# A change to a kernel

A Trainium2 kernel in raw Bass. Each change is traced through the code before it is run; then its result is given, and at the end why.

## The inputs

From the reference program:

~~~python
kernel_name = 'mk_xattn_ffn_d2_seqx_r4_952b55'
~~~

The reference program's inputs, by name, type and shape:

~~~text
x: float32 [8, 256, 256]
ctx_1024: float32 [8, 256, 256]
L0_ffn_w_gate: float32 [768, 256]
L0_ffn_w_up: float32 [768, 256]
L0_ffn_w_down: float32 [256, 768]
L1_xattn_Wq: float32 [256, 256]
L1_xattn_bq: float32 [256]
L1_xattn_Wk: float32 [256, 256]
L1_xattn_bk: float32 [256]
L1_xattn_Wv: float32 [256, 256]
L1_xattn_bv: float32 [256]
L1_xattn_Wo: float32 [256, 256]
L1_xattn_bo: float32 [256]
L1_ffn_W1: float32 [8, 256, 512]
L1_ffn_b1: float32 [8, 512]
L1_ffn_W2: float32 [8, 512, 256]
L1_ffn_b2: float32 [8, 256]
L1_ffn_Wr: float32 [256, 8]
L1_ffn_br: float32 [8]
~~~

## The kernel

This version passes the check below. Parts that the changes do not touch are left out, as marked.

~~~python
from contextlib import ExitStack
import concourse.bass as bass
from concourse import mybir
F32 = mybir.dt.float32
BF16 = mybir.dt.bfloat16
I32 = mybir.dt.int32
ALU = mybir.AluOpType
ACT = mybir.ActivationFunctionType
AX = mybir.AxisListType
RED = bass.bass_isa.ReduceOp
ds = bass.ds
P = 128
EPS = 1e-5
MASKED = -1e18
BIG = 1e18
class Count:
    def __init__(self, eng, sem):
        self.eng, self.sem, self.base, self.n = eng, sem, 0, 0
    def mark(self, ins):
        ins.then_inc(self.sem, 1)
        self.n += 1
        return self.base + self.n
    def wait(self):
        self.eng.wait_ge(self.sem, self.base + self.n)
    def enter(self, i, first, per):
        self.start = self.base + self.n
        self.base, self.n, self.per = self.start + (i - first) * per, 0, per
    def leave(self, times):
        assert self.n == self.per, self.n
        self.base, self.n = self.start + times * self.per, 0
class Steps:
    def __init__(self):
        self.base, self.n = 0, 0
# ... lines 34 to 40 left out
        self.base, self.n, self.per = self.start + i * per, 0, per
    def leave(self, times):
        assert self.n == self.per, self.n
        self.base, self.n = self.start + times * self.per, 0
def wait(eng, sem, value):
    if isinstance(value, int) and value <= 0:
        return
    eng.wait_ge(sem, value)
def build(nc, A, out):
    x, ctx_in = A["x"], A["ctx_1024"]
    B, S, D = x.shape
    T = B * S // P
    N = B * S
    H, HD = 16, D // 16
    KD = D // P
    F0 = A["L0_ffn_w_gate"].shape[0]
    KF = F0 // P
    QB = 32
# ... lines 59 to 64 left out
    with es:
        def sb(name, shape, dt=F32):
            return es.enter_context(nc.sbuf_tensor(name, shape, dt))
        def sem(name):
            return es.enter_context(nc.semaphore(name))
# ... lines 70 to 72 left out
        PS = es.enter_context(nc.psum_tensor("PS", [P, 8, 512], F32))
# ... lines 74 to 76 left out
        small = sb("small", [P, 5 * H * H])
# ... lines 78 to 99 left out
        w_in = sem("w_in")
        wa_in = sem("wa_in")
        dve_step = sem("dve_step")
        var_ready = sem("var_ready")
# ... lines 104 to 107 left out
        NS, NC = 4, 4
        ST = P * NC
        NJ = P // 8
        NBLK = NS * NJ
        NMAC = NBLK // 4
        NU = NS * 4
        ROWS = 6 * HD + 8 + H + 1
# ... lines 115 to 117 left out
        qst, kst = [[arena[:, (2 * o + par) * H * ST // 2:(2 * o + par + 1) * H * ST // 2].bitcast(BF16)
# ... lines 119 to 121 left out
        rawg = arena[:, a0:a0 + KD * F0].rearrange("p (f i) -> p f i", f=KF)
        rawu = arena[:, a0 + KD * F0:a0 + 2 * KD * F0].rearrange("p (f i) -> p f i", f=KF)
        rawd = arena[:, a0 + 2 * KD * F0:a0 + 3 * KD * F0].rearrange("p (o i) -> p o i", o=KD)
# ... lines 125 to 132 left out
        def split_words(words):
            return words.bitcast(BF16).rearrange("p (h a d) -> p h a d", h=H, a=6)
        part_buf = [split_words(wspace[:, 768 * k:768 * k + 768]) for k in range(4)]
        rest_buf = [wspace[:, 3072 + D * k:3072 + D * k + D].rearrange("p (h d) -> p h d", h=H) for k in range(4)]
        zq = [wspace[:, 4096 + D * k:4096 + D * k + D] for k in range(2)]
        sig = sb("sig", [P, 4, CH])
        work = sb("work", [P, 4 * KF * P])
        pt_more = sb("pt_more", [P, 4, S // P, S])
        prob = [sig[:, k, :] for k in range(4)]
# ... lines 142 to 147 stand in the diff
        val = [work[:, 2048 + 512 * k:2560 + 512 * k].rearrange("p (g v) -> p g v", v=QB) for k in range(2)]
# ... lines 149 to 155 stand in the diff
        negt0 = sb("negt0", [96, 2, P], BF16)
        shift = sb("shift", [P, T])
        shift_ready = sem("shift_ready")
# ... lines 159 to 165 stand in the diff
        m_ready, l_ready = sem("m_ready"), sem("l_ready")
        m2_ready, k_ready, k_step = sem("m2_ready"), sem("k_ready"), sem("k_step")
        half0_ready, half1_ready = sem("half0_ready"), sem("half1_ready")
        a_scores, a_max, a_neg, a_turned, a_negt = (
            sem("a_scores"), sem("a_max"), sem("a_neg"), sem("a_turned"), sem("a_negt"))
# ... lines 171 to 182 left out
        FIRST_UNITS = 8
        MAIN_Q = [u for u in range(FIRST_UNITS, 8 * NS) if u % 2]
# ... lines 185 to 199 stand in the diff
        def wide(v, n):
            return v.unsqueeze(2).broadcast_to((P, H, n, HD))
# ... lines 202 to 229 stand in the diff
                BANK7.append(("back", 4 * BACK_AT[i][0] + BACK_AT[i][1]))
        def before_on(bank, kind, k):
            n = bank.index((kind, k))
            return bank[n - 1] if n else (("half0", "half1")[bank is BANK7], FIRST_UNITS - 1)
# ... lines 234 to 262 left out
        HP = S // P
# ... lines 264 to 284 left out
        on = om[1].rearrange("p a b -> p (a b)")[:, 0:512].rearrange("p (h d) -> p h d", h=HP)
        oT = ok[0].rearrange("p a b -> p (a b)")[:, 0:512].rearrange("p (k n) -> p k n", k=KD)
        yo = ok[1].rearrange("p a b -> p (a b)")[:, 0:512].rearrange("p (h d) -> p h d", h=HP)
        select_row = sb("select_row", [96, H, P], BF16)
# ... lines 289 to 325 left out
        EARLY = T - 2 * HP
# ... lines 327 to 332 left out
        LAG = 4
# ... lines 334 to 348 left out
        def parts(w, name):
            first, n, step = (QPOS, KPOS)[w][name]
# ... lines 351 to 368 left out
        before = sb("before", [P, P])
# ... lines 370 to 379 left out
        first = sb("first", [P, T])
# ... lines 381 to 413 left out
        def turned_copy(copy, par, m, k):
            return copy(stackT[par][m // 4][:, 4 * (m % 4):4 * (m % 4) + 4, :].rearrange("p h n -> p (h n)"),
                        side[k][0:NP6, :].bitcast(BF16))
        @block.gpsimd
# ... lines 418 to 441 stand in the diff
                g.wait()
            g.mark(pool.affine_select(out=comb[:, HD:HD + 1], in_=comb[:, HD:HD + 1], compare_op=ALU.not_equal,
                                      fill=1.0, base=-(ROWS - 1), pattern=[[0, 1]], channel_multiplier=1))
            g.mark(pool.memset(magic[:], MAGIC))
            for k in range(2):
                g.mark(pool.affine_select(out=select_pat[:], in_=select_pat[:], compare_op=ALU.not_equal, fill=1.0,
                                          base=-32 * k, pattern=[[-1, H]], channel_multiplier=1))
                g.wait()
            pool.nop(nofuse=True).then_inc(pat_ready, 1)
            def query_mid(u):
                pool.wait_ge(r_ready, nth(u) + 1)
                pool.tensor_copy(part(u, "mid"), wide(rest_buf[slot(u)], 2)).then_inc(m2_ready, 1)
# ... lines 454 to 459 left out
            g.mark(pool.affine_select(out=before[:], in_=before[:], compare_op=ALU.is_ge, fill=0.0, base=-1,
                                      pattern=[[1, P]], channel_multiplier=-1))
# ... lines 462 to 471 left out
            def weight_chunk(k):
                if k == 0:
                    pool.wait_ge(scale_set, 1)
                chunk = raw[:, GC * k:GC * k + GC, :]
                each = [v[:, GC * k:GC * k + GC].unsqueeze(2).broadcast_to((P, GC, QB)) for v in (winv, wscale)]
                wq.mark(pool.tensor_tensor(chunk, chunk, each[0], ALU.mult))
                wq.wait()
                wq.mark(pool.tensor_scalar(chunk, chunk, MAGIC, 1.0, ALU.add, ALU.mult))
                wq.wait()
                wq.mark(pool.tensor_scalar(chunk, chunk, -MAGIC, 1.0, ALU.add, ALU.mult))
                wq.wait()
                pool.tensor_tensor(chunk, chunk, each[1], ALU.mult).then_inc(w_ready, 1)
            ks = Count(pool, k_step)
            def key_parts0(u):
# ... lines 486 to 492 stand in the diff
                ks.mark(pool.tensor_tensor(rest_, src, part(u, "high")[:, :, 0, :], ALU.subtract))
                ks.wait()
                ks.mark(pool.tensor_copy(part(u, "mid"), wide(rest_, 2)))
# ... lines 496 to 508 stand in the diff
                                          RED.absmax).then_inc(gall_ready, 1)
            all_max(0, 0)
            all_max(1, 1)
            def gate_int(cc, f, u):
                pool.wait_ge(gm_ready, u + 1)
                apart(pool)
                pool.tensor_scalar(gq[f], gq[f], -MAGIC, 1.0, ALU.add, ALU.mult).then_inc(gk_ready, 1)
            def sixteen(f, u):
# ... lines 517 to 519 left out
                pool.tensor_scalar(sg, sg, 65536.0, MAGIC, ALU.mult, ALU.add).then_inc(pool_step, 1)
                pool.wait_ge(pool_step, u + 1)
                apart(pool)
                pool.tensor_scalar(sg, sg, -MAGIC, 1.0, ALU.add, ALU.mult).then_inc(n_ready, 1)
# ... lines 524 to 550 left out
            steps = Steps(), Steps()
# ... lines 552 to 593 left out
        @block.sync
        def _(sp):
# ... lines 596 to 614 stand in the diff
                sp.dma_start(bqk[:, k, :], A["L1_xattn_" + name].partition_broadcast(P)).then_inc(b_in, 16)
            for k, name in enumerate(("bv", "bo")):
                sp.dma_start(bvo[:, k, :], A["L1_xattn_" + name].partition_broadcast(P)).then_inc(b_in, 16)
            sp.dma_start(Wr[:], A["L1_ffn_Wr"].rearrange("(k p) e -> p k e", p=P)).then_inc(b_in, 16)
            sp.dma_start(brB[:], A["L1_ffn_br"].partition_broadcast(P)).then_inc(b_in, 16)
            sp.wait_ge(zero_set, 1)
# ... lines 621 to 623 left out
            def load_ctx(b, par):
                if not (isinstance(b, int) and b < 2):
                    sp.wait_ge(pe7, ctx_turned(b - 2))
                sp.dma_start(ct[par], ctx_dram[:, ds(HP * b, HP), :]).then_inc(ct_in[par], 16)
            sp.wait_ge(x2_done, T)
# ... lines 629 to 632 left out
            sp.dma_start(W1, w1_dram).then_inc(e_in, 16)
            sp.dma_start(W2, w2_dram).then_inc(e_in, 16)
# ... lines 635 to 668 left out
        def _(act):
            def first_deviation(k, a, b):
                act.wait_ge(var_ready, k)
                act.activation(rstd[:, a:b], var[:, a:b], ACT.Sqrt).then_inc(sd_ready, 1)
            def z_of(u):
# ... lines 674 to 680 stand in the diff
                   .then_inc(zq_ready, 1)
# ... lines 682 to 688 stand in the diff
                    act.wait_ge(c_in[sn], 16)
                src = zq[k % 2] if o else C[:, NC * sn + k, :]
                act.copy(part(u, "high"), wide(src.rearrange("p (h d) -> p h d", h=H), 3)).then_inc(h_ready, 1)
            def mid0(u):
                act.wait_ge(r_ready, nth(u) + 1)
                act.copy(part(u, "mid"), wide(rest_buf[slot(u)], 2)).then_inc(m_ready, 1)
            def take_half0(u):
                sn = u // 8
                act.wait_ge(turn_done, 2 * turn(u) + 1)
                wait(act, a_second, NJ * (sn - 1))
                wait(act, v_done, 4 * (sn - 1))
                act.copy(half_stack(u, 0), half_psum(u, 0)).then_inc(half0_ready, 1)
            def exp(b):
                act.wait_ge(a_second, b + 1)
                wait(act, a_weighed, b - 3)
                act.activation(prob[b % 4], PS[:, 2 + b % 2, :], ACT.Exp, scale=float(HD) ** -0.5).then_inc(a_exp, 1)
            def take_values(m):
                act.wait_ge(v_done, m + 1)
                wait(act, a_weighed, 4 * (m - 1))
                act.copy(val[m % 2].rearrange("p g v -> p (g v)"), PS[:, 6, :]).then_inc(v_ready, 1)
# ... lines 709 to 715 stand in the diff
                act.copy(weight_group(n), PS[:, 6, :]).then_inc(wt_copied, 1)
            for u in (0, 2, 4, 6):
                high0(u)
            first_deviation(1, 0, 4)
# ... lines 720 to 727 left out
            take_half0(0)
            z_of(5)
            high0(5)
# ... lines 731 to 759 stand in the diff
                act.copy(zT[:, :, h * 2 * P:(h + 1) * 2 * P],
# ... lines 761 to 809 left out
            product(0, 1)
# ... lines 811 to 817 stand in the diff
            def side_step(step, v, par):
                k = BANK[step]
                n = steps[k].next()
                if step == "turn z":
                    act.wait_ge(pe6, n)
                    act.copy(zTb, side[0].rearrange("p (k n) -> p k n", k=KD)).then_inc(ev6, 1)
                elif step == "turn ctx":
                    act.wait_ge(pe7, n)
                    act.copy(cTb, side[1].rearrange("p (k n) -> p k n", k=KD)).then_inc(ev7, 1)
                elif step == "turn out":
                    act.wait_ge(pe7, n)
                    act.copy(oT, side[1].rearrange("p (k n) -> p k n", k=KD)).then_inc(ev7, 1)
                elif step.startswith("rows"):
                    act.wait_ge(pe7, n)
                    act.copy(zr[int(step[5:]) % 2], side[1].rearrange("p (k n) -> p k n", k=KD)).then_inc(ev7, 1)
                elif step.startswith("parts") and k == 1:
                    act.wait_ge(pe7, n)
                    turned_copy(act.copy, par, int(step[6:]), 1).then_inc(ev7, 1)
            def high_parts(h):
                act.wait_ge(ev6, steps[0].now())
                act.wait_ge(ev7, steps[1].now())
                act.copy(parts(0, "high")[:, H * h:H * (h + 1)], qkf[:, 0, h].rearrange("p (j d) -> p j d", d=HD)
                         .unsqueeze(2).broadcast_to((P, H, 3, HD))).then_inc(high_ready, 1)
            def mid_parts(v):
                act.wait_ge(rest_ready, 2 * v + 1)
                act.copy(parts(0, "mid"), rest[:, 0:512].rearrange("p (j d) -> p j d", d=HD)
                         .unsqueeze(2).broadcast_to((P, HP * H, 2, HD))).then_inc(mid_ready, 1)
            def deviation(k, a=0, b=T):
                act.wait_ge(var_ready, k)
                act.activation(rstd[:, a:b], var[:, a:b], ACT.Sqrt).then_inc(sd_ready, 1)
            def exp(b, h):
# ... lines 849 to 851 left out
                act.activation(PT[h % NPT], st_bank[h % 2], ACT.Exp, scale=float(HD) ** -0.5).then_inc(e_done, 1)
            def take_half(b, half):
                act.wait_ge(pv_done, H * b + 8 * (half + 1))
                act.copy(OT[:, 2 * half:2 * half + 2, :].rearrange("p g n -> p (g n)"), PS[:, 4 + half, :])\
                   .then_inc(ot_ready, 1)
            def round_(v, par, before=True, after=True):
                for h in range(H):
                    b, _, hb = lagged(v, par, h, LAG)
                    if h == 4 and before:
                        take_half(v - 1, 1)
# ... lines 862 to 868 stand in the diff
                        high_parts(h - 3)
# ... lines 870 to 873 left out
            for step in FIRST:
                side_step(step, 0, 0)
                if step == "project 1":
                    for h in range(HP):
                        high_parts(h)
                    act.copy(parts(1, "high"), qkf[:, 1].rearrange("p h (j d) -> p (h j) d", d=HD).unsqueeze(2)
                             .broadcast_to((P, HP * H, 3, HD))).then_inc(k_high, 1)
                    mid_parts(0)
                    act.wait_ge(rest_ready, 2)
                    act.copy(parts(1, "mid"), rest[:, 512:1024].rearrange("p (j d) -> p j d", d=HD)
                             .unsqueeze(2).broadcast_to((P, HP * H, 2, HD))).then_inc(k_mid, 1)
            round_(0, 0, before=False)
            with act.Fori(0, B // 2 - 1) as i:
# ... lines 887 to 890 left out
                for k in range(2):
                    steps[k].leave(B // 2 - 1)
            round_(B - 1, 1, after=False)
            for h in range(H - LAG, H):
                exp(B - 1, h)
# ... lines 896 to 902 stand in the diff
                act.wait_ge(et_done, j + 1)
                wait(act, h_done, j - 1)
                act.copy(ezT[par], PS[:, par, 0:D].rearrange("p (k n) -> p k n", k=KD)).then_inc(et_copied, 1)
# ... lines 906 to 922 left out
        def _(dve):
            st = Count(dve, dve_step)
            def norm_stats(k, a=0, b=T):
                st.wait()
                mean_, tmp_, var_, rstd_ = mean[:, a:b], tmp[:, a:b], var[:, a:b], rstd[:, a:b]
                st.mark(dve.tensor_tensor(mean_, stats[:, a:b, 1], stats[:, a:b, 4], ALU.add))
                st.mark(dve.tensor_tensor(tmp_, stats[:, a:b, 1], stats[:, a:b, 4], ALU.subtract))
                st.mark(dve.tensor_tensor(var_, stats[:, a:b, 2], stats[:, a:b, 5], ALU.add))
                st.wait()
                st.mark(dve.tensor_tensor(tmp_, tmp_, tmp_, ALU.mult))
                st.mark(dve.tensor_scalar(mean_, mean_, 0.5, None, ALU.mult))
                st.mark(dve.tensor_scalar(var_, var_, 1.0 / D, EPS, ALU.mult, ALU.add))
                st.wait()
                dve.scalar_tensor_tensor(out=var_, in0=tmp_, scalar=0.25, in1=var_, op0=ALU.mult,
                                         op1=ALU.add).then_inc(var_ready, 1)
                dve.wait_ge(sd_ready, k)
                st.mark(dve.reciprocal(rstd_, rstd_))
                st.wait()
                st.mark(dve.tensor_tensor(tmp_, rstd_, rstd_, ALU.mult))
                st.wait()
                st.mark(dve.tensor_tensor(tmp_, tmp_, var_, ALU.mult))
                st.wait()
                st.mark(dve.tensor_scalar(tmp_, tmp_, -0.5, 1.5, ALU.mult, ALU.add))
                st.wait()
                st.mark(dve.tensor_tensor(rstd_, rstd_, tmp_, ALU.mult))
                st.wait()
# ... lines 949 to 962 left out
            st.mark(dve.transpose(ramp_t[:, 0:QB], ramp[:, 0:QB]))
            st.wait()
            st.mark(dve.tensor_tensor(ramp_t[:, QB:QB + 1], ramp_t[:, 0:1], ramp_t[:, QB:QB + 1], ALU.add))
            st.wait()
# ... lines 967 to 972 stand in the diff
                        first_bn(t)
                norm_stats(k, a, b)
                dve.scalar_tensor_tensor(out=shift[:, a:b], in0=mean[:, a:b], scalar=-1.0, in1=rstd[:, a:b],
                                         op0=ALU.mult, op1=ALU.mult).then_inc(shift_ready, 1)
            def first_bn(t):
                if t % 4 == 0:
                    dve.wait_ge(x_in[t // 4], 16)
                st.mark(dve.bn_stats(stats[:, t, :], X[:, t, :]))
            def rest_of(u):
                sn, k, o = split(u)
                dve.wait_ge(h_ready, nth(u) + 1)
                src = zq[k % 2] if o else C[:, NC * sn + k, :]
                dve.tensor_tensor(rest_buf[slot(u)], src.rearrange("p (h d) -> p h d", h=H), part(u, "high")[:, :, 0, :],
                                  ALU.subtract).then_inc(r_ready, 1)
            def low(u):
                if u % 2 == 0:
                    dve.wait_ge(m_ready, nth(u) + 1)
                else:
                    dve.wait_ge(m2_ready, u // 2 + 1)
                dve.wait_ge(r_ready, nth(u) + 1)
                dve.tensor_tensor(part(u, "low")[:, :, 0, :], rest_buf[slot(u)], part(u, "mid")[:, :, 0, :], ALU.subtract)\
                   .then_inc(l_ready, 1)
            def take_half1(u):
                sn = u // 8
                dve.wait_ge(turn_done, 2 * turn(u) + 2)
                wait(dve, a_second, NJ * (sn - 1))
                wait(dve, v_done, 4 * (sn - 1))
                dve.tensor_copy(half_stack(u, 1), half_psum(u, 1)).then_inc(half1_ready, 1)
# ... lines 1001 to 1014 left out
            def take_back(sn, qq):
                k = 4 * sn + qq
                dve.wait_ge(back_done, k + 1)
                o = PS[:, back_bank(sn, qq), :].rearrange("p (i c v) -> p i c v", i=4, c=NC)
                den_ = sums[:].rearrange("p (i c) -> p i c", i=4)
                st.mark(dve.reciprocal(den_, o[:, :, :, HD]))
                st.wait()
                dve.tensor_tensor(turned_out, o[:, :, :, 0:HD], den_.unsqueeze(3).broadcast_to((P, 4, NC, HD)), ALU.mult)                   .then_inc(back_ready, 1)
                dve.wait_ge(back_ready, k + 1)
                xq = X[:, NC * sn:NC * sn + NC, 64 * qq:64 * qq + 64].rearrange("p c (i d) -> p i c d", i=4)
                dve.tensor_tensor(xq, xq, turned_out, ALU.add).then_inc(x1_ready, 1)
            def bn(t):
                dve.wait_ge(x1_ready, 4 * (t // NC + 1))
# ... lines 1028 to 1036 left out
            low(6)
            take_half1(0)
            rest_of(3)
            low(1)
# ... lines 1041 to 1081 stand in the diff
                    st.wait()
# ... lines 1083 to 1092 stand in the diff
                bn(t)
            for qq in range(4):
# ... lines 1095 to 1101 stand in the diff
                    dve.wait_ge(z_ready, t + 1)
                    st.mark(dve.tensor_reduce(amax[:, 0, t // 4:t // 4 + 1], Zall[:, t - 3:t + 1, :], AX.XY, ALU.max,
                                              apply_absolute_value=True))
            st.wait()
            def quant_scale(k, slot, n, factor=None):
                dve.tensor_reduce(gmax[:, slot:slot + 1], amax[:, slot, 0:n], AX.X, ALU.max).then_inc(amax_ready, 1)
# ... lines 1108 to 1146 left out
            def up_step(cc, f, u, before=True):
                late = cc if f > 2 else cc - 1, (f - 3) % KF, u - 3
# ... lines 1149 to 1204 left out
            def product_int(i, par):
# ... lines 1206 to 1208 left out
                dve.tensor_scalar(ok[par], om[par], MAGIC, None, ALU.subtract).then_inc(ok_ready, 1)
            def residual(t, par):
                dve.wait_ge(down_done, t + 1)
                dve.scalar_tensor_tensor(out=x_tile(t), in0=PS[:, 6 + par, 0:D], scalar=qs[:, 8:9], in1=x_tile(t),
                                         op0=ALU.mult, op1=ALU.add).then_inc(x2_done, 1)
# ... lines 1214 to 1218 left out
            with dve.Fori(1, T // 2) as i:
# ... lines 1220 to 1222 left out
                product_int(i, 1)
                residual(2 * i, 0)
# ... lines 1225 to 1231 stand in the diff
            def zs(b):
                wait(dve, pe6, steps[0].now())
# ... lines 1234 to 1281 left out
            def rest_parts(v, w):
                dve.wait_ge(high_ready, HP * (v + 1)) if w == 0 else dve.wait_ge(k_high, v + 1)
                dve.tensor_tensor(both[:, 32 * w:32 * w + 32, :], qkf[:, w].rearrange("p h (j d) -> p (h j) d", d=HD),
                                  stack[:, w, :, 2, :], ALU.subtract).then_inc(rest_ready, 1)
            def low_parts(v, w):
                dve.wait_ge((mid_ready, k_mid)[w], v + 1)
                dve.wait_ge(rest_ready, 2 * v + 1 + w)
                dve.tensor_tensor(parts(w, "low")[:, :, 0, :], both[:, 32 * w:32 * w + 32, :],
                                  stack[:, w, :, 5, :], ALU.subtract).then_inc(low_ready, 1)
# ... lines 1291 to 1293 left out
            def max_parts(v, g):
# ... lines 1295 to 1299 left out
                dve.tensor_tensor(part[1], m, part[0], ALU.subtract).then_inc(neg_ready, 1)
            def route_row(t):
                normalise(t, Z[:, t, :]).then_inc(zr_ready, 1)
            def round_(v, par, before=True, after=True):
                for h in range(H):
                    row_max(v, h)
# ... lines 1306 to 1312 stand in the diff
                    if h % LAG == LAG - 1:
                        max_parts(v, g)
                    todo = planned(h, before, after)
                    first = len(todo) - 1 if h % LAG == LAG - 1 else len(todo)
                    first = max(first, 0)
# ... lines 1318 to 1337 left out
            with dve.Fori(0, B // 2 - 1) as i:
# ... lines 1339 to 1344 left out
                for k in range(2):
                    steps[k].leave(B // 2 - 1)
# ... lines 1347 to 1353 stand in the diff
                side_step(step, 0, 0)
            dve.wait_ge(ev6, steps[0].now())
# ... lines 1356 to 1366 left out
            dve.tensor_tensor(onehot, iota_e[:].unsqueeze(1).broadcast_to((P, T, E)),
                              first[:].unsqueeze(2).broadcast_to((P, T, E)), ALU.is_equal).then_inc(onehot_ready, 1)
# ... lines 1369 to 1478 left out
        def _(pe):
            def bank_free(bank, kind, k):
                kind, k = before_on(bank, kind, k)
                if kind == "half0":
                    pe.wait_ge(half0_ready, k + 1)
                elif kind == "half1":
                    pe.wait_ge(half1_ready, k + 1)
                elif kind == "values":
# ... lines 1487 to 1492 stand in the diff
                bank_free(BANK6, "weights", n)
                if n == 0:
# ... lines 1495 to 1500 left out
            def prepare(u):
                if u < FIRST_UNITS or u % 2:
                    pe.wait_ge(l_ready, nth(u) + 1)
                else:
# ... lines 1505 to 1511 stand in the diff
                    for h in range(8):
                        ins = pe.transpose(bank[:, P * h:P * h + P],
                                           part_buf[slot(u)][:, 8 * half + h].rearrange("p a d -> p (a d)"), identb[:])
                    ins.then_inc(turn_done, 1)
            def where(b):
                return b // NJ, b // NJ % 2, b % NJ
            def scores(b):
                sn, par, j = where(b)
                if j == 0:
# ... lines 1521 to 1539 stand in the diff
                        ins = pe.matmul(PS[:, 6, QB * (4 * k + c):QB * (4 * k + c) + QB], group(kst[par], c, j),
                                        comb[0:ROWS, :], start=True, stop=True)
                ins.then_inc(v_done, 1)
            def scores_less_max(b):
# ... lines 1544 to 1549 stand in the diff
                    dst = PS[:, 2 + b % 2, P * c:P * c + P]
                    pe.matmul(dst, group(kst[par], c, j), group(qst[par], c, j), start=True, stop=False)
                    ins = pe.matmul(dst, select_row[:, 4 * (b % 4) + c, :], negt0[:, m % 2, :], start=False, stop=True)
# ... lines 1553 to 1564 left out
            def turn_back(sn, qq):
                if sn < NS - 1:
                    bank_free(BANK7, "back", 4 * sn + qq)
                elif qq == 1:
                    pe.wait_ge(wt_copied, len(WEIGHTS_AT))
                else:
                    pe.wait_ge(back_ready, 4 * sn + (qq - 1 if qq else 0))
                pe.wait_ge(out_ready, 4 * (sn + 1))
                by_head = out_t[sn % 2].rearrange("p (n q) -> p q n", q=H)
                for k in range(4):
# ... lines 1575 to 1584 stand in the diff
                if 0 <= i - S2_LAG < NBLK:
                    scores_less_max(i - S2_LAG)
                if i % 4 == 0 and 4 <= i <= NBLK:
# ... lines 1588 to 1640 left out
            steps = Steps(), Steps()
# ... lines 1642 to 1742 left out
            def round_(v, par, loads, before=True, after=True):
                for h in range(H):
# ... lines 1745 to 1750 left out
                    first = 1 if h == LAG - 1 else len(todo)
# ... lines 1752 to 1859 left out
~~~

## The check

Each version is built for the chip and then run in the instruction-level simulator with its race detector on. The run must end, and the outputs must be finite and agree with the reference within bounds. A version can fail by a data race, a semaphore race, a deadlock, NaN or inf, wrong values, a read of memory that it has not written, or a refusal by the build. The simulator fills memory that was never written with NaN and refuses most reads of bytes that still belong to an earlier tile. The race detector takes semaphore waits and drains, with what follows from them, as order. Queue order serves between TensorE's matmuls and transposes, except in the row-tile case below; on another engine it does not order a compute instruction's write after an earlier compute instruction's read, whatever the distance. It also counts as data races, when nothing orders them, two engines on one PSUM bank and 32-partition quadrant, reads included; two matmuls from different row tiles of one tiling mode into one bank and quadrant; and two Pool instructions in which different Q7 cores both read or both write the same 16 partitions, the cores being counted from each operand's start partition. A wait on an engine's compute instruction covers its earlier compute instructions. Most reads of SBUF or PSUM bytes last written under another tensor's name are refused, padding included.

## Change 1, to the kernel above

~~~diff
--- before.py
+++ after.py
@@ -142,6 +142,10 @@
         for more in (sig[:].rearrange("p a b -> p (a b)"), pt_more[:].rearrange("p a b c -> p (a b c)")):
             part_buf += [split_words(more[:, 768 * k:768 * k + 768]) for k in range(2)]
             rest_buf += [more[:, 1536 + D * k:1536 + D * k + D].rearrange("p (h d) -> p h d", h=H) for k in range(2)]
+        for k in range(2):
+            at = 1024 * k
+            part_buf.append(split_words(work[:, at:at + 768]))
+            rest_buf.append(work[:, at + 768:at + 1024].rearrange("p (h d) -> p h d", h=H))
         ramp, ramp_t = work[:, 2048:2048 + P], work[:, 2048 + P:2048 + P + 33]
         select_pat = sb("select_pat", [96, H], BF16)
         mask_src = [work[P - QB:P, 1024 * o:1024 * o + 1024].bitcast(BF16) for o in range(2)]
@@ -149,7 +153,7 @@
         out_t = [pt_more[:].rearrange("p a b c -> p (a b c)"), zflat[:, 0:4 * ST]]
         sums = sb("sums", [P, 16])
         turned_out = small[:, 0:256].rearrange("p (i c d) -> p i c d", i=4, c=NC)
-        mask_pat = sb("mask_pat", [P, 2, 8, H], BF16)
+        mask_pat = sb("mask_pat", [P, 2, H, 8], BF16)
         comb = sb("comb", [P, QB], BF16)
         neg0 = sb("neg0", [P, 2, 16])
         nst0 = sb("nst0", [P, 2, 96], BF16)
@@ -159,7 +163,7 @@
         pat_ready = sem("pat_ready")
         mask_ready = sem("mask_ready")
         ident_ready, select_ready = sem("ident_ready"), sem("select_ready")
-        mask_in = sem("mask_in")
+        mask_in = [sem(f"mask_in{k}") for k in range(2)]
         zq_ready = sem("zq_ready")
         turn_done = sem("turn_done")
         h_ready, r_ready = sem("h_ready"), sem("r_ready")
@@ -185,15 +189,17 @@
         MAIN_K = [u for u in range(FIRST_UNITS, 8 * NS) if u % 2 == 0]
         QPOS = {"high": (0, 3, 2), "mid": (3, 2, 2), "low": (1, 1, 1)}
         KPOS = {"high": (1, 3, 1), "mid": (0, 2, 5), "low": (4, 1, 1)}
-        START = [0, 2, 4, 6, 1, 3, 5, 7]
+        ORDER = [0, 2, 4, 6, 1, 3, 5, 7]
         def turn(u):
-            return START.index(u) if u < FIRST_UNITS else u
+            return 8 * (u // 8) + ORDER.index(u % 8)
         def nth(u):
-            return START.index(u) if u < FIRST_UNITS else FIRST_UNITS + MAIN_Q.index(u)
+            return ORDER.index(u) if u < FIRST_UNITS else FIRST_UNITS + MAIN_Q.index(u)
         def slot(u):
-            return u if u < FIRST_UNITS else u % 4
+            if u < FIRST_UNITS or u % 2 == 0:
+                return u if u < FIRST_UNITS else u % 4
+            return (1, 3, 8, 9)[u // 2 % 4]
         def last_user(u):
-            return u - 8 if u < 12 else u - 4
+            return u - 8 if u < 12 or u % 2 else u - 4
         def part(u, name):
             first, n, step = (KPOS, QPOS)[u % 2][name]
             return part_buf[slot(u)][:, :, first:first + step * (n - 1) + 1:step, :]
@@ -202,28 +208,33 @@
         def half_bank(u, half):
             return 2 * (turn(u) % 4) + half if u < FIRST_UNITS else 6 + half
         def half_psum(u, half):
-            return PS[0:6 * HD, half_bank(u, half), :].bitcast(BF16).rearrange("p (h n) -> p n h", h=8)
+            return PS[0:6 * HD, half_bank(u, half), :].bitcast(BF16).rearrange("p (h j n) -> p j h n", h=8, n=8)
         def half_stack(u, half):
             sn, k, o = split(u)
-            return (kst, qst)[o][sn % 2][0:6 * HD, k, :].rearrange("p (n h) -> p n h", h=H)[:, :, 8 * half:8 * half + 8]
-        NEGB0 = PS[0:96, 1, 0:P // 2].bitcast(BF16)
+            return (kst, qst)[o][sn % 2][0:6 * HD, k, :].rearrange("p (j h n) -> p j h n", h=H, n=8)[:, :, 8 * half:8 * half + 8]
+        NEGB0 = PS[0:96, 7, 0:P // 2].bitcast(BF16)
         def back_bank(sn, qq):
             return 7 if sn < NS - 1 else 7 - qq % 2
-        UNIT_AT = {NJ * (u // 8 - 1) + (5, 6, 7, 9, 10, 11, 13, 14)[u % 8]: u for u in range(FIRST_UNITS, 8 * NS)}
-        Z_AT = {i - 4: u for i, u in UNIT_AT.items() if u % 2}
-        H_AT = {i - 3: u for i, u in UNIT_AT.items() if u % 2}
-        L_AT = {i - 1: u for i, u in UNIT_AT.items() if u % 2}
+        def at(*steps):
+            order = [ORDER[k] for k in range(8)][8 - len(steps):]
+            return {NJ * (sn - 1) + i: 8 * sn + u for sn in range(1, NS) for i, u in zip(steps, order)}
+        UNIT_AT = at(5, 6, 8, 9, 10, 12, 13, 14)
+        Z_AT, H_AT = at(4, 5, 7, 8), at(5, 6, 8, 9)
+        R_AT, L_AT = at(6, 7, 9, 10), at(8, 9, 11, 12)
         BACK_AT = {NJ * (sn + 2) + qq: (sn, qq) for sn in range(NS - 1) for qq in range(4)}
         BN_AT = {NJ * (sn + 2) + 4 + k: NC * sn + k for sn in range(NS - 2) for k in range(NC)}
         WEIGHTS_AT = {i: n for n, i in enumerate([i for i in range(NJ * 3, NBLK + 1) if i % 4 != 3])}
-        NORM_AT, SCALE_AT = 8, 13
+        NORM_AT, SCALE_AT, SELECT_AT = 3, 18, 1
+        AMAX_AT = {7: 0, 11: 1, 15: 2, 17: 3}
         BANK6, BANK7 = [], []
         for i in range(NBLK + PV_LAG):
             if i % 4 == 3 and i < NBLK:
                 BANK6.append(("values", i // 4))
+            if i % 4 == 0 and 4 <= i <= NBLK:
+                BANK7.append(("max", i // 4 - 1))
             if i in UNIT_AT:
-                BANK6.append(("half0", UNIT_AT[i]))
-                BANK7.append(("half1", UNIT_AT[i]))
+                BANK6.append(("half0", turn(UNIT_AT[i])))
+                BANK7.append(("half1", turn(UNIT_AT[i])))
             if i in WEIGHTS_AT:
                 BANK6.append(("weights", WEIGHTS_AT[i]))
             if i in BACK_AT:
@@ -418,24 +429,8 @@
         def _(pool):
             g = Count(pool, pool_setup)
             g.mark(pool.memset(select_pat[:], 0.0))
-            g.mark(pool.memset(mask_pat[:, 0], 0.0))
-            g.mark(pool.memset(mask_pat[:, 1], 1.0))
             g.mark(pool.memset(comb[:], 0.0))
             g.wait()
-            M0 = 6 * HD
-            mq, mk = mask_pat[:, 0], mask_pat[:, 1]
-            g.mark(pool.affine_select(out=mq, in_=mq, compare_op=ALU.not_equal, fill=-BIG, base=-M0,
-                                      pattern=[[-1, 8], [0, H]], channel_multiplier=1))
-            g.mark(pool.affine_select(out=mk, in_=mk, compare_op=ALU.not_equal, fill=0.0, base=-M0,
-                                      pattern=[[-1, 8], [0, H]], channel_multiplier=1))
-            g.wait()
-            g.mark(pool.affine_select(out=mq, in_=mq, compare_op=ALU.not_equal, fill=-BIG, base=-M0 - 8,
-                                      pattern=[[0, 8], [-1, H]], channel_multiplier=1))
-            g.mark(pool.affine_select(out=mk, in_=mk, compare_op=ALU.is_ge, fill=0.0, base=M0 + 8 - 1,
-                                      pattern=[[0, 8], [1, H]], channel_multiplier=-1))
-            g.wait()
-            pool.affine_select(out=mk, in_=mk, compare_op=ALU.is_ge, fill=1.0, base=M0 + 8 + H - 1,
-                               pattern=[[0, 8], [0, H]], channel_multiplier=-1).then_inc(pat_ready, 1)
             for k in (0, 1, 4):
                 g.mark(pool.affine_select(out=comb[:, 0:HD], in_=comb[:, 0:HD], compare_op=ALU.not_equal, fill=1.0,
                                           base=-HD * k, pattern=[[-1, HD]], channel_multiplier=1))
@@ -486,7 +481,7 @@
                 sn, k, _ = split(u)
                 if k == 0:
                     pool.wait_ge(c_in[sn], 16)
-                pool.wait_ge(turn_done, 2 * last_user(u) + 2)
+                pool.wait_ge(turn_done, 2 * turn(last_user(u)) + 2)
                 src, rest_ = C[:, NC * sn + k, :].rearrange("p (h d) -> p h d", h=H), rest_buf[slot(u)]
                 ks.mark(pool.tensor_copy(part(u, "high"), wide(src, 3)))
                 ks.wait()
@@ -496,13 +491,16 @@
                 ks.wait()
                 pool.tensor_tensor(part(u, "low")[:, :, 0, :], rest_, part(u, "mid")[:, :, 0, :], ALU.subtract)\
                     .then_inc(k_ready, 1)
-            for u in range(FIRST_UNITS, 8 * NS):
-                if u % 2 == 0:
-                    key_parts0(u)
-                else:
-                    query_mid(u)
-                    if u // 2 >= 8:
-                        weight_chunk(u // 2 - 8)
+            for sn in range(1, NS):
+                for u in ORDER:
+                    if u % 2 == 0:
+                        key_parts0(8 * sn + u)
+                    else:
+                        query_mid(8 * sn + u)
+                        if sn > 1 and u < 7:
+                            weight_chunk(3 * (sn - 2) + u // 2)
+            weight_chunk(6)
+            weight_chunk(7)
             def all_max(k, slot):
                 pool.wait_ge(amax_ready, k + 1)
                 pool.partition_all_reduce(gall[:, slot:slot + 1], gmax[:, slot:slot + 1], P,
@@ -596,19 +594,21 @@
             def load_quarter(q):
                 sp.dma_start(C[:, 4 * q:4 * q + 4, :], ctx_dram[:, 4 * q:4 * q + 4, :]).then_inc(c_in[q], 16)
                 sp.dma_start(X[:, 4 * q:4 * q + 4, :], x_dram[:, 4 * q:4 * q + 4, :]).then_inc(x_in[q], 16)
+            def load_masks(par):
+                for o in range(2):
+                    sp.dma_start((qst, kst)[o][par][6 * HD:ROWS],
+                                 mask_src[o][0:ROWS - 6 * HD].unsqueeze(1).broadcast_to((ROWS - 6 * HD, NC, H * P)))\
+                      .then_inc(mask_in[par], 16)
             load_quarter(0)
             load_quarter(1)
+            sp.wait_ge(mask_ready, 2)
+            load_masks(0)
+            load_quarter(2)
+            load_quarter(3)
+            load_masks(1)
             sp.dma_start(rawg, A["L0_ffn_w_gate"].rearrange("(f p) i -> p f i", p=P)).then_inc(w_in, 16)
             sp.dma_start(rawu, A["L0_ffn_w_up"].rearrange("(f p) i -> p f i", p=P)).then_inc(w_in, 16)
             sp.dma_start(rawd, A["L0_ffn_w_down"].rearrange("(o p) i -> p o i", p=P)).then_inc(w_in, 16)
-            load_quarter(2)
-            load_quarter(3)
-            sp.wait_ge(mask_ready, 2)
-            for par in range(2):
-                for o in range(2):
-                    sp.dma_start((qst, kst)[o][par][6 * HD:ROWS],
-                                 mask_src[o][0:ROWS - 6 * HD].unsqueeze(1).broadcast_to((ROWS - 6 * HD, NC, H * P)))\
-                      .then_inc(mask_in, 16)
             for k, name in enumerate(("Wq", "Wk", "Wv", "Wo")):
                 sp.dma_start(rawa[:, k], A["L1_xattn_" + name].rearrange("(o p) i -> p o i", p=P)).then_inc(wa_in, 16)
             for k, name in enumerate(("bq", "bk")):
@@ -674,7 +674,7 @@
                 sn, k, _ = split(u)
                 t = NC * sn + k
                 if k == 0:
-                    act.wait_ge(shift_ready, min(sn + 1, 3))
+                    act.wait_ge(shift_ready, min(sn + 1, 2))
                 if u >= 4:
                     act.wait_ge(r_ready, nth(u - 4) + 1)
                 act.activation(zq[k % 2], X[:, t, :], ACT.Identity, bias=shift[:, t:t + 1], scale=rstd[:, t:t + 1])\
@@ -682,7 +682,10 @@
             def high0(u):
                 sn, k, o = split(u)
                 if u >= FIRST_UNITS:
-                    act.wait_ge(turn_done, 2 * last_user(u) + 2)
+                    act.wait_ge(turn_done, 2 * turn(last_user(u)) + 2)
+                    if slot(u) >= 8:
+                        act.wait_ge(mask_in[0], 32)
+                        act.wait_ge(mask_in[1], 32)
                 if o:
                     act.wait_ge(zq_ready, u // 2 + 1)
                 elif k == 0:
@@ -709,7 +712,8 @@
             def take_out(m):
                 act.wait_ge(a_weighed, 4 * m + 4)
                 wait(act, back_done, 4 * (m // 4 - 1))
-                act.copy(out_t[m // 4 % 2][:, ST * (m % 4):ST * (m % 4) + ST], PS[:, 4 + m % 2, :])\
+                act.copy(out_t[m // 4 % 2][:, ST * (m % 4):ST * (m % 4) + ST].rearrange("p (k n h) -> p k h n", h=H, n=8),
+                         PS[:, 4 + m % 2, :].rearrange("p (k h n) -> p k h n", h=H, n=8))\
                    .then_inc(out_ready, 1)
             def copy_weights(n):
                 act.wait_ge(wt_done, n + 1)
@@ -731,29 +735,26 @@
             take_half0(2)
             z_of(7)
             high0(7)
-            for u in (4, 6, 1):
-                take_half0(u)
-            first_deviation(2, 4, 8)
-            for u in (3, 5, 7):
+            for u in (4, 6, 1, 3, 5, 7):
                 take_half0(u)
             for i in range(NBLK + PV_LAG + 2):
+                if i - 1 in UNIT_AT:
+                    take_half0(UNIT_AT[i - 1])
+                if i % 4 == 0 and 4 <= i <= NBLK:
+                    take_values(i // 4 - 1)
+                if i - 1 in WEIGHTS_AT:
+                    copy_weights(WEIGHTS_AT[i - 1])
                 if 0 <= i - S2_LAG < NBLK:
                     exp(i - S2_LAG)
-                if i % 4 == 3 and i < NBLK:
-                    take_values(i // 4)
-                if i in UNIT_AT:
-                    take_half0(UNIT_AT[i])
                 if i % 4 == 3 and i >= 11:
                     take_out(i // 4 - 2)
+                if i == NORM_AT:
+                    first_deviation(2, 4, T)
                 if i in Z_AT:
                     z_of(Z_AT[i])
                 if i in H_AT:
                     high0(H_AT[i])
-                if i == NORM_AT:
-                    first_deviation(3, 8, T)
-                if i in WEIGHTS_AT:
-                    copy_weights(WEIGHTS_AT[i])
-            act.wait_ge(var_ready, 4)
+            act.wait_ge(var_ready, 3)
             act.activation(rstd[:], var[:], ACT.Sqrt).then_inc(sd_ready, 1)
             for h in range(T // 2):
                 act.wait_ge(zt_done, h + 1)
@@ -811,7 +812,7 @@
             with act.Fori(1, T // 2) as i:
                 product(i, 0)
                 product(i, 1)
-            act.wait_ge(var_ready, 5)
+            act.wait_ge(var_ready, 4)
             act.activation(rstd[:], var[:], ACT.Sqrt).then_inc(sd_ready, 1)
             steps = Steps(), Steps()
             pe_side, ev_side = (pe6, pe7), (ev6, ev7)
@@ -862,7 +863,7 @@
                     if h >= LAG or before:
                         exp(b, hb)
                     if not after and h == 2:
-                        deviation(6, 0, EARLY)
+                        deviation(5, 0, EARLY)
                     for step in planned(h, before, after):
                         side_step(step, v + 1, 1 - par)
                     if after and h in (3, 4):
@@ -896,7 +897,7 @@
             take_half(B - 1, 1)
             for step in FINISH:
                 side_step(step, B + 1, 1)
-            deviation(7, EARLY, T)
+            deviation(6, EARLY, T)
             for step in LATE:
                 side_step(step, 0, 0)
             def rows(j, par):
@@ -967,6 +968,24 @@
             st.mark(dve.tensor_scalar(ident[:], ramp, ramp_t[:, QB:QB + 1], None, ALU.is_equal))
             st.wait()
             dve.tensor_copy(identb[:], ident[:]).then_inc(ident_ready, 1)
+            M0 = 6 * HD
+            edge = slice(P - QB, P)
+            row = ramp_t[edge, QB:QB + 1]
+            def along(first, n, axis):
+                return ramp[edge, first:first + n].unsqueeze(axis).broadcast_to((QB, H, 8))
+            same, late = small[edge, 0:P].rearrange("p (h t) -> p h t", t=8), ramp_t[edge, 0:1]
+            st.mark(dve.tensor_scalar(same, along(M0, 8, 1), row, None, ALU.is_equal))
+            st.mark(dve.tensor_scalar(late, row, float(ROWS - 1), None, ALU.is_ge))
+            st.wait()
+            st.mark(dve.scalar_tensor_tensor(out=mask_pat[edge, 0], in0=along(M0 + 8, H, 2), scalar=row, in1=same,
+                                             op0=ALU.is_equal, op1=ALU.add))
+            st.mark(dve.scalar_tensor_tensor(out=mask_pat[edge, 1], in0=along(M0 + 7, H, 2), scalar=row, in1=same,
+                                             op0=ALU.is_ge, op1=ALU.subtract))
+            st.wait()
+            for o in range(2):
+                dve.tensor_scalar(mask_src[o].rearrange("p (r n) -> p r n", r=H), mask_pat[edge, o]
+                                  .rearrange("p h t -> p (h t)").unsqueeze(1).broadcast_to((QB, H, P)),
+                                  late if o else -BIG, None, ALU.add if o else ALU.mult).then_inc(mask_ready, 1)
             def first_norm(k, a, b, counted=True):
                 for t in range(a, b):
                     if counted:
@@ -1041,41 +1060,42 @@
             take_half1(2)
             rest_of(5)
             low(3)
-            dve.wait_ge(pat_ready, 2)
-            for o in range(2):
-                dve.tensor_copy(mask_src[o].rearrange("p (r n) -> p r n", r=H), mask_pat[P - QB:P, o]
-                                .rearrange("p t h -> p (t h)").unsqueeze(1).broadcast_to((QB, H, P)))\
-                   .then_inc(mask_ready, 1)
-            dve.tensor_copy(select_row[:], select_pat[:].unsqueeze(2).broadcast_to((96, H, P))).then_inc(select_ready, 1)
             take_half1(4)
             rest_of(7)
             low(5)
             take_half1(6)
             low(7)
-            take_half1(1)
-            first_norm(2, 4, 8)
-            for u in (3, 5, 7):
+            for u in (1, 3, 5, 7):
                 take_half1(u)
             WQ = NQ // 4
-            for i in range(NBLK + 4):
+            for i in range(NBLK + 5):
+                if i - 1 in UNIT_AT:
+                    take_half1(UNIT_AT[i - 1])
                 if i < NBLK:
                     row_max0(i)
-                if i in UNIT_AT:
-                    take_half1(UNIT_AT[i])
+                if i - 1 in BACK_AT:
+                    take_back(*BACK_AT[i - 1])
                 if i % 4 == 3 and i < NBLK:
                     max_parts0(i // 4)
                 if i % 4 == 0 and i >= 4 and i <= NBLK:
                     take_turned(i // 4 - 1)
-                if i in H_AT:
-                    rest_of(H_AT[i])
-                if i < 8:
-                    first_bn(8 + i)
+                if i in R_AT:
+                    rest_of(R_AT[i])
+                if i in L_AT:
+                    low(L_AT[i])
+                if i < 3:
+                    for t in range(4 * i + 4, 4 * i + 8):
+                        first_bn(t)
+                if i == SELECT_AT:
+                    dve.wait_ge(pat_ready, 1)
+                    dve.tensor_copy(select_row[:], select_pat[:].unsqueeze(2).broadcast_to((96, H, P)))\
+                       .then_inc(select_ready, 1)
                 if i == NORM_AT:
-                    first_norm(3, 8, T, counted=False)
-                if SCALE_AT - 4 <= i < SCALE_AT:
-                    if i == SCALE_AT - 4:
+                    first_norm(2, 4, T, counted=False)
+                if i in AMAX_AT:
+                    if AMAX_AT[i] == 0:
                         dve.wait_ge(w_in, 48)
-                    q = i - (SCALE_AT - 4)
+                    q = AMAX_AT[i]
                     st.mark(dve.tensor_reduce(wscale[:, WQ * q:WQ * q + WQ], raw[:, WQ * q:WQ * q + WQ, :], AX.X, ALU.max,
                                               apply_absolute_value=True))
                 if i == SCALE_AT:
@@ -1083,10 +1103,6 @@
                     st.mark(dve.tensor_scalar(wscale, wscale, 1.0 / 7.0, 1e-12, ALU.mult, ALU.max))
                     st.wait()
                     dve.reciprocal(winv, wscale).then_inc(scale_set, 1)
-                if i in L_AT:
-                    low(L_AT[i])
-                if i in BACK_AT:
-                    take_back(*BACK_AT[i])
                 if i in BN_AT:
                     bn(BN_AT[i])
             for t in range(2 * NC, 3 * NC):
@@ -1095,7 +1111,7 @@
                 take_back(NS - 1, qq)
             for t in range(3 * NC, T):
                 bn(t)
-            norm_stats(4)
+            norm_stats(3)
             for t in range(T):
                 normalise(t, Zall[:, t, :]).then_inc(z_ready, 1)
                 if t % 4 == 3:
@@ -1225,7 +1241,7 @@
                 st.leave(T // 2 - 1)
             residual(T - 1, 1)
             dve.memset(nst[:], 0.0).then_inc(init_ready, 1)
-            norm_stats(5)
+            norm_stats(4)
             dve.wait_ge(b_in, 96)
             steps = Steps(), Steps()
             pe_side, ev_side = (pe6, pe7), (ev6, ev7)
@@ -1306,7 +1322,7 @@
                     if after and h == 0:
                         zs(v + 1)
                     if not after and h == 2:
-                        norm_stats(6, 0, EARLY)
+                        norm_stats(5, 0, EARLY)
                     if not after and 2 < h < EARLY + 3:
                         route_row(h - 3)
                     g = h // LAG
@@ -1347,7 +1363,7 @@
             round_(B - 1, 1, after=False)
             for step in FINISH:
                 side_step(step, B + 1, 1)
-            norm_stats(7, EARLY, T)
+            norm_stats(6, EARLY, T)
             for t in range(EARLY, T):
                 route_row(t)
             for step in LATE:
@@ -1487,6 +1503,8 @@
                     pe.wait_ge(v_ready, k + 1)
                 elif kind == "weights":
                     pe.wait_ge(wt_copied, k + 1)
+                elif kind == "max":
+                    pe.wait_ge(a_negt, k + 1)
                 else:
                     pe.wait_ge(back_ready, k + 1)
             def turn_weights(n):
@@ -1505,7 +1523,7 @@
                     pe.wait_ge(k_ready, MAIN_K.index(u) + 1)
                 for half in range(2):
                     if u >= FIRST_UNITS:
-                        bank_free((BANK6, BANK7)[half], f"half{half}", u)
+                        bank_free((BANK6, BANK7)[half], f"half{half}", turn(u))
                     elif turn(u) >= 4:
                         pe.wait_ge((half0_ready, half1_ready)[half], turn(u) - 3)
                     bank = PS[0:6 * HD, half_bank(u, half), :].bitcast(BF16)
@@ -1521,19 +1539,22 @@
                     pe.wait_ge(half0_ready, 8 * (sn + 1))
                     pe.wait_ge(half1_ready, 8 * (sn + 1))
                 if b == 0:
-                    pe.wait_ge(mask_in, 16 * 4)
+                    pe.wait_ge(mask_in[0], 32)
+                if b == NJ:
+                    pe.wait_ge(mask_in[1], 32)
                 wait(pe, a_max, b - 1)
-                if b % 4 == 1:
-                    wait(pe, a_negt, b // 4)
                 for c in range(NC):
                     ins = pe.matmul(PS[:, b % 2, P * c:P * c + P], group(qst[par], c, j), group(kst[par], c, j),
                                     start=True, stop=True)
                 ins.then_inc(a_scores, 1)
             def turn_max(m):
+                bank_free(BANK7, "max", m)
                 pe.wait_ge(a_neg, m + 1)
                 pe.transpose(NEGB0, nst0[:, m % 2, :], identb[:]).then_inc(a_turned, 1)
             def values0(m):
                 bank_free(BANK6, "values", m)
+                if m == 0:
+                    pe.wait_ge(pat_ready, 1)
                 for k in range(4):
                     sn, par, j = where(4 * m + k)
                     for c in range(NC):
@@ -1544,6 +1565,8 @@
                 sn, par, j = where(b)
                 m = b // 4
                 wait(pe, a_exp, b - 1)
+                if b == 0:
+                    pe.wait_ge(select_ready, 1)
                 if b % 4 == 0:
                     pe.wait_ge(a_negt, m + 1)
                 for c in range(NC):
@@ -1575,10 +1598,9 @@
                     ins = pe.transpose(PS[:, back_bank(sn, qq), P * k:P * k + P], by_head[:, 4 * qq + k], ident[:])
                 ins.then_inc(back_done, 1)
             pe.wait_ge(ident_ready, 1)
-            for u in START:
+            for u in ORDER:
                 prepare(u)
             pe.wait_ge(init_ready, 1)
-            pe.wait_ge(select_ready, 1)
             for i in range(NBLK + PV_LAG):
                 if i < NBLK:
                     scores(i)
~~~

### Trace

1. Hunks in order.
 - Slots 8 and 9 are added over `work[:, 0:2048]`.
 - `mask_pat` becomes `[P, 2, H, 8]`, and `mask_in` becomes two semaphores.
 - `turn`, `nth`, `slot` and `last_user` are rewritten.
 - The stack columns go from (n h) to (j h n).
 - `NEGB0` moves from PSUM bank 1 to bank 7.
 - `UNIT_AT`, `Z_AT`, `H_AT`, `L_AT`, `NORM_AT` and `SCALE_AT` are rewritten, and BANK7 gains `max`; `half` entries carry turn numbers.
 - Pool loses the mask building, so `pat_ready` gets one increment. Key, query and weight order changes.
 - SP loads the masks earlier, per parity.
 - ACT: `high0` waits on the masks, `take_out` permutes, the loop is reordered, and deviations are renumbered.
 - DVE: masks are built from `ramp`, the loop is reordered, and norms are renumbered.
 - PE: `turn_max` gets a bank wait; the `select_ready`, `pat_ready` and `mask_in` waits move.

2. Slots. `part_buf` has 4 + 2 + 2 entries, then the appended 8 and 9, each with 768 + 256 words: 0..1023 and 1024..2047. For odd u, 9→1, 11→3, 13→8, 15→9, and 17→1 again, so `u - 8` is the last user. For even u, 8→0 (last 0), 10→2 (last 2), 12→0 (last 8), 14→2 (last 10), 16→0 (last 12). All match. Units 5 and 7 held slots 5 and 7, so the wait of 13 on 5 is merely extra.

3. Do slots 8 and 9 overwrite `mask_src`, which lies on partitions 96..127 of the same words? The first writer is `high0(13)`, and it executes `act.wait_ge(mask_in[0], 32)` and `mask_in[1], 32`. Each semaphore gets two DMAs of 16, so 32 is the full count. Pool's `mid` and DVE's `rest_of` follow through `h_ready` and `r_ready`. `ramp` and `val` begin at 2048 and do not overlap the slots. `val` is written after `v_done`, hence after the parity-0 mask DMAs that followed `mask_ready`. The order is closed.

4. Mask values. `row` is the partition number p, since `ident` compares `ramp` with it. `same` is 1 at t = p-96.
 - Query: (104+h == p) + same, times -BIG. This equals the old fill on rows 96..119 and zero from 120 on.
 - Key: (103+h >= p) - same. Rows 96..103 give 1 except at t = p-96. Row 104 gives 0 at h=0 and 1 for h≥1, as the old `base=M0+8-1` did. Rows from 120 give 0, then `late` adds 1.
 
 The highest column is 103+15 = 118 or 104+15 = 119, inside 128. All inputs start at partition 96, so no two VectorE inputs differ in quadrant. `late` overwrites `ramp_t[edge, 0:1]`, whose earlier read was marked and waited. Each dependent pair has `st.wait()` between.

5. Column order. `half_psum` reads (h j n) with h=8, n=8, giving j=16: 8·16·8 = 1024 bf16, one bank. `half_stack` writes j·128 + h·8 + n, and the mask flattens as h·8 + t, so the two agree. Queries and keys share one order, and the max and select rows are order-blind. `take_out` reads `(k h n)` and writes `(k n h)` with k=4, so `by_head` sees tokens by heads as before. The body of `group` is left out; blocks of 128 columns are what the shapes show.

6. Unit timetable for sn=1. `UNIT_AT` is 5:8, 6:10, 8:12, 9:14, 10:9, 12:11, 13:13, 14:15. `Z_AT` is 4:9, 5:11, 7:13, 8:15, with H at 5, 6, 8, 9, R at 6, 7, 9, 10 and L at 8, 9, 11, 12. `z_of(13)` at 7 needs r of 9, made at DVE step 6. `z_of(15)` at 8 needs r of 11, made at 7. `m2_ready` for 9 is 5, Pool's fifth query. Pool reaches it after `key_parts0(14)`, which needs turn_done 2·9+2 = 20, from PE step 6. No cycle appears.

7. Bank 7. PE issues `turn_max` before the omitted rest of its loop, matching BANK7's max, half1, back order. At i=4, max 0 waits half1_ready 8. At i=5, unit 8 waits a_negt 1, from DVE step 4. At i=8, max 1 is freed by half1 of turn 9 (DVE step 7), and unit 12 needs a_negt 2, from DVE step 8's `take_turned`, which precedes `low(9)`. At i=32, max 7 then back 0; at i=33, back 1 needs `take_back` in DVE step 33, after `row_max0(33)`, whose scores PE issued first. At i=64, max 15 precedes back 8, and the final turn back waits back_ready 12, which covers it. In layer 0's attention only PE and DVE touch this bank, so with the waits above no collision is left. The old wait on `a_negt` in `scores` guarded bank 1, which now has `a_max` alone and needs no more.

8. Bank 6. Units never fall on i%4 == 3. Values at 7 wait half0 of turn 9, copied at ACT step 7's head. Unit 12 at i=8 waits v_ready 2, from ACT step 8, whose a_weighed bound is 0. Weights at 48..64 without i%4==3 number 13, and the copies run one step later. PV_LAG and S2_LAG are left out. PE's `scores_less_max` stands before `turn_max`, so S2_LAG is above 4, and no `exp` precedes `first_deviation(2)` at step 3.

9. For sn=2, ACT step 22 opens with `take_half0(16)`, waiting a_second 16. PE reaches that block at 15+S2_LAG, ahead of `prepare` in its step, so a lag up to 7 suffices; the old loop had a similar bound at unit 17.

10. Norms. DVE steps 0..2 cover tiles 4..15, and `first_norm(2, 4, T)` runs at 3. The ACT waits are 1, 2, 3, 4, 5, 6 and the DVE calls are 1..6, so they agree. `min(sn+1, 2)` fits two shift increments.

11. Moved waits. `comb` is covered by pat_ready 1 in `values0(0)`, and `select_row` by `select_ready` at b=0. The Pool nop follows `g.wait()`, so its increment comes after completion. Masks of parity 1 are waited at b=16. Weight chunks run 0,1,2 then 3,4,5 then 6,7, after `scale_set` from DVE step 18, with the four maxima at 7, 11, 15 and 17.

12. SP waits `mask_ready, 2` before quarters 2 and 3. DVE builds the masks straight after `identb`, needing no later load, so no loop forms.

13. Weighing. No fault is found. The riskiest access is the write of slots 8 and 9 over the mask source, closed by the two `mask_in` waits in `high0`. Bank 7 sharing comes next, closed by `bank_free(BANK7, "max", m)`. The remaining doubt lies in the unseen lags and `group`. The forecast is that the version passes.

Verdict before the run: it passes the check (chance of passing: 77 in 100).

### Result

The version passed the check.

## Why change 1 passed

A near version failed with a semaphore race:

~~~text
SemaphoreRace: PE (I-4972) waits for semaphore $119 mask_in >= 32, which can be met by SP (I-727) (incremented it to 16), SP (I-728) (incremented it to 32) and also by SP (I-733) (incremented it to 48), SP (I-734) (incremented it to 64): on hardware the wait may pass after either.
~~~

From that version to this one (the hunks that bear on the fault; 5 others are left out):

~~~diff
--- before.py
+++ after.py
@@ -164,5 +164,5 @@
         mask_ready = sem("mask_ready")
         ident_ready, select_ready = sem("ident_ready"), sem("select_ready")
-        mask_in = sem("mask_in")
+        mask_in = [sem(f"mask_in{k}") for k in range(2)]
         zq_ready = sem("zq_ready")
         turn_done = sem("turn_done")
@@ -599,5 +599,5 @@
                     sp.dma_start((qst, kst)[o][par][6 * HD:ROWS],
                                  mask_src[o][0:ROWS - 6 * HD].unsqueeze(1).broadcast_to((ROWS - 6 * HD, NC, H * P)))\
-                      .then_inc(mask_in, 16)
+                      .then_inc(mask_in[par], 16)
             load_quarter(0)
             load_quarter(1)
@@ -685,5 +685,6 @@
                     act.wait_ge(turn_done, 2 * turn(last_user(u)) + 2)
                     if slot(u) >= 8:
-                        act.wait_ge(mask_in, 16 * 4)
+                        act.wait_ge(mask_in[0], 32)
+                        act.wait_ge(mask_in[1], 32)
                 if o:
                     act.wait_ge(zq_ready, u // 2 + 1)
@@ -1538,7 +1540,7 @@
                     pe.wait_ge(half1_ready, 8 * (sn + 1))
                 if b == 0:
-                    pe.wait_ge(mask_in, 16 * 2)
+                    pe.wait_ge(mask_in[0], 32)
                 if b == NJ:
-                    pe.wait_ge(mask_in, 16 * 4)
+                    pe.wait_ge(mask_in[1], 32)
                 wait(pe, a_max, b - 1)
                 for c in range(NC):
~~~

The easiest place to break was the early mask load. `load_masks(0)` and `load_masks(1)` are now issued apart, and `scores` at `b == 0` needs only parity 0's rows. Each parity has its own semaphore: `.then_inc(mask_in[par], 16)`. Two DMAs of 16 make 32, so `pe.wait_ge(mask_in[0], 32)` can be met only by both parity-0 loads.

The near version kept one `mask_in` for all four DMAs and waited `16 * 2` at `b == 0`. Its message names that wait on PE: increments by I-727 and I-728 reach 32, but I-733 and I-734 can also supply them. SP issues all four without waiting between them, and the Trainium skill's DMA page says completion is not FIFO per issuing engine and asks for one semaphore per in-flight slot. So 32 could be reached while parity-0 mask rows were still stale.

The same split serves `high0`: for slots 8 and 9 both 32-waits must pass before ACT overwrites the words of `mask_src`, the DMAs' source. The kernel before change 1 also used one semaphore, but its wait was `16 * 4`, the full sum, which no partial set of DMAs can meet.

The trace in hindsight. The forecast was right. Step 3 decided it: it counts two DMAs of 16 per semaphore and calls 32 "the full count", the fact that the near version lacked; step 11 adds only that "Masks of parity 1 are waited at b=16". Neither says that a shared count would race. Recounted and right: the slots in step 2, the mask edges 118 and 119 in step 4, the 13 weights in step 8. Step 5 leaned on the unseen `group`, steps 8 and 9 on the unseen lags, step 7 on the omitted rest of PE's loop; the pass settles these for the simulator. On a chip: not run.

To carry over. When one wait on a semaphore shared by several DMAs in flight is lowered from the full sum to a part of it, check whether the other DMAs can supply any part of that count, being ordered neither after the wait nor after the increments it counts; if they can, keep the full sum or give each group waited for separately its own semaphore.
